# A change to a kernel

A Trainium2 kernel in raw Bass. Each change is traced through the code before it is run; then its result is given, and at the end why.

## The inputs

From the reference program:

~~~python
kernel_name = 'mk_seq_preln_d1_jaxref_r8_1f655e'
_drawn_inputs = setup_inputs
def setup_inputs(seed: int=0):
    np.random.seed(seed)
    _w = jnp.asarray
    def _L0_attn_setup():
        import jax, jax.numpy as jnp
        import numpy as np
        B, T, D, H = (4, 256, 128, 16)
        HD = D // H
        EPS = 1e-05
        NEG = 10000000000.0
        key = jax.random.key(seed)
        k1, k2, k3 = jax.random.split(key, 3)
        return {'target': jax.random.normal(k1, (B, T, D), dtype=jnp.float32), 'w_qkv': jax.random.normal(k2, (D, 3 * D), dtype=jnp.float32) * 0.02, 'w_proj': jax.random.normal(k3, (D, D), dtype=jnp.float32) * (0.02 / np.sqrt(24.0)), 'b_proj': jnp.zeros((D,), dtype=jnp.float32), 'ln_gamma': jnp.ones((D,), dtype=jnp.float32), 'ln_beta': jnp.zeros((D,), dtype=jnp.float32)}
    _L0_attn_in = _L0_attn_setup()
    def _L0_ffn_setup():
        import jax, jax.numpy as jnp
        import numpy as np
        D_MODEL = 128
        D_HIDDEN = 512
        NUM_BANKS = 16
        NUM_SELECTED = 2
        key = jax.random.key(seed)
        ks = jax.random.split(key, 7)
        s = 0.02
        return {'tensor': jax.random.normal(ks[0], (4, 128, D_MODEL), dtype=jnp.float32), 'Wr': jax.random.normal(ks[1], (D_MODEL, NUM_BANKS), dtype=jnp.float32) * s, 'br': jnp.zeros((NUM_BANKS,), dtype=jnp.float32), 'W1': jax.random.normal(ks[2], (NUM_BANKS, D_MODEL, D_HIDDEN), dtype=jnp.float32) * s, 'b1': jnp.zeros((NUM_BANKS, D_HIDDEN), dtype=jnp.float32), 'W2': jax.random.normal(ks[3], (NUM_BANKS, D_HIDDEN, D_MODEL), dtype=jnp.float32) * s, 'b2': jnp.zeros((NUM_BANKS, D_MODEL), dtype=jnp.float32)}
    _L0_ffn_in = _L0_ffn_setup()
    _d = {'L0_attn_target': _L0_attn_in['target'], 'L0_attn_w_qkv': _L0_attn_in['w_qkv'], 'L0_attn_w_proj': _L0_attn_in['w_proj'], 'L0_attn_b_proj': _L0_attn_in['b_proj'], 'L0_attn_ln_gamma': _L0_attn_in['ln_gamma'], 'L0_attn_ln_beta': _L0_attn_in['ln_beta'], 'L0_ffn_Wr': _L0_ffn_in['Wr'], 'L0_ffn_br': _L0_ffn_in['br'], 'L0_ffn_W1': _L0_ffn_in['W1'], 'L0_ffn_b1': _L0_ffn_in['b1'], 'L0_ffn_W2': _L0_ffn_in['W2'], 'L0_ffn_b2': _L0_ffn_in['b2']}
    _x0 = _d['L0_attn_target']
    _d['L0_attn_target'] = jax.random.normal(jax.random.fold_in(jax.random.key(seed), 1), (8, 512, 128), dtype=_x0.dtype)
    del _x0
    return _d
def setup_inputs(seed=0):
    import zlib
    import numpy as np
    out = dict(_drawn_inputs(seed))
    spreads = {'L0_attn_b_proj': (0.0, 0.1),
     'L0_attn_ln_gamma': (1.0, 0.2),
     'L0_attn_ln_beta': (0.0, 0.1),
     'L0_ffn_br': (0.0, 0.8),
     'L0_ffn_b1': (0.0, 0.8),
     'L0_ffn_b2': (0.0, 0.8)}
    factors = {'L0_attn_w_qkv': 8.0,
     'L0_attn_w_proj': 8.0,
     'L0_ffn_Wr': 7.653,
     'L0_ffn_W1': 8.0,
     'L0_ffn_W2': 8.0}
    for name, (base, spread) in spreads.items():
        noise = np.random.default_rng([zlib.crc32(name.encode()), seed]).standard_normal(out[name].shape)
        drawn = base * np.exp(spread * noise) if base else spread * noise
        out[name] = jnp.asarray(drawn.astype(out[name].dtype))
    for name, factor in factors.items():
        out[name] = (out[name] * factor).astype(out[name].dtype)
    return out
~~~

## The kernel

This version passes the check below. Parts that the changes do not touch are left out, as marked.

~~~python
from contextlib import ExitStack
import concourse.bass as bass
from concourse import mybir
F32 = mybir.dt.float32
BF16 = mybir.dt.bfloat16
I32 = mybir.dt.int32
U32 = mybir.dt.uint32
ALU = mybir.AluOpType
ACT = mybir.ActivationFunctionType
AX = mybir.AxisListType
P = 128
EPS = 1e-5
# ... lines 13 to 20 left out
EXTRA = {
# ... lines 22 to 33 left out
    (2, 3): [("SCATTER0", -2)],
    (2, 4): [("LN2N", -1), ("KOUT", 2), ("SCATTER1", -2)],
    (2, 5): [("X1", -1), ("STA", 2)],
# ... lines 37 to 47 stand in the diff
    E, _, HID = w1.shape
    H, HD, G = 16, D // 16, 4
    HH = H // 2
    NT = T // P
    NS = H // G
    ROWS = T * B + P
    TILES = (2 * B * T + E * (P - 1)) // P
    TILES += TILES % 2
    HC = HID // P
    RW = D + 2
    KQ = 9 * HD
    MROW = 96
    SCALE = float(HD) ** -0.5
    assert D == P and NT == 4 and NS == 4 and B % 2 == 0
    routed = nc.dram_tensor("routed_rows", [E * ROWS + P, RW], F32).ap()
# ... lines 63 to 67 left out
    with ctx:
        def sb(name, shape, dt=F32):
            return ctx.enter_context(nc.sbuf_tensor(name, shape, dt))
        def sem(name):
            return ctx.enter_context(nc.semaphore(name))
# ... lines 73 to 75 left out
        before = sb("before", [P, P], BF16)
# ... lines 77 to 84 left out
        w_raw = sb("w_raw", [P, 3 * D])
        wq_p = sb("wq_p", [P, D])
        wk_p = sb("wk_p", [P, D])
        wp = sb("wp", [P, D])
        wr = sb("wr", [P, E])
        brb = sb("brb", [P, E])
# ... lines 91 to 99 stand in the diff
        parts = [sb(f"parts{i}", [P, 3, T], BF16) for i in range(2)]
        resid = sb("resid", [P, T])
        qs = sb("qs", [P, 2, H, T], BF16)
        ks = sb("ks", [P, 2, H, T], BF16)
# ... lines 104 to 113 left out
        xr = sb("xr", [P, NT, D])
        xnr = sb("xnr", [P, NT, D])
# ... lines 116 to 124 left out
        rows = [[sb(f"rows{i}{c}", [P, NT, RW]) for c in range(2)] for i in range(2)]
# ... lines 126 to 146 left out
        nt_f = sb("nt_f", [P, E])
        cum3 = sb("cum3", [P, E, E])
        cum = sb("cum", [P, E])
# ... lines 150 to 166 stand in the diff
        OFF = [0, G * 512, G * 896, G * 1152]
        QN = [T - P * k for k in range(NT)]
        prob_of = [pr[:, OFF[k]:OFF[k] + G * QN[k]].rearrange("p (h q) -> p h q", h=G) for k in range(NT)]
        pU = ctx.enter_context(nc.psum_tensor("pU", [P, 2, 2, 512], F32))
        pS = ctx.enter_context(nc.psum_tensor("pS", [P, 2, 512], F32))
        pO = ctx.enter_context(nc.psum_tensor("pO", [P, 512], F32))
        pM = ctx.enter_context(nc.psum_tensor("pM", [P, 512], F32))
# ... lines 174 to 180 stand in the diff
        s_w1 = sem("w1_in")
        s_w2 = sem("w2_in")
        s_wperm = sem("q_k_weights_ordered")
        s_b1 = sem("b1_turned")
        s_x = [sem(f"x_in{i}") for i in range(2)]
        s_stat = [sem(f"ln{k}_stats") for k in range(3)]
        s_mv = [sem(f"ln{k}_mean_var") for k in range(3)]
        s_coef = [sem(f"ln{k}_coef") for k in range(3)]
        s_norm = [sem(f"ln{k}_normed") for k in range(3)]
# ... lines 190 to 199 left out
        s_qout = sem("q_parts_out")
        s_kout = sem("k_parts_out")
# ... lines 202 to 209 left out
        s_mr = [sem(f"maxima_in_stack{i}") for i in range(2)]
        s_s = sem("bank_scores")
# ... lines 212 to 227 left out
        s_r = sem("router_product")
        s_lg = sem("router_steps")
        s_le = sem("router_exp")
        s_cp = sem("prefix_product")
        s_cs = sem("place_steps")
# ... lines 233 to 245 stand in the diff
        s_y = sem("y_product")
        s_yb = sem("y_bias")
        s_yi = sem("y_rows_known")
        s_yg = sem("y_gated")
        s_ys = [sem(f"y_stored{i}") for i in range(2)]
        s_fin = [sem(f"results_in{i}") for i in range(B)]
# ... lines 252 to 254 left out
        def due(n):
            return max(n, 0) if isinstance(n, int) else n
        def held(eng, n):
            if isinstance(n, int):
                return due(n)
            n = eng.to_reg(n)
            eng.wait_ge(s_const, 1)
            return n
# ... lines 263 to 287 left out
                            do(name, i, g)
                    elif has(0):
                        do(name, i, g)
# ... lines 291 to 309 stand in the diff
                                 q_parts[q, i, half][None, :, :].to_broadcast([3, HD, HH * T])).then_inc(s_st[half], 16)
# ... lines 311 to 322 stand in the diff
                        sp.wait_ge(s_norm[0], held(sp, n + 1))
                        sp.dma_start(xn_store[n].rearrange("(i p) d -> p i d", p=P), xn[:, :, :]).then_inc(s_xout, 16)
                    elif name == "RELOAD":
# ... lines 326 to 328 left out
                        sp.dma_start(xr[:, :, :], x_in[n].rearrange("(i p) d -> p i d", p=P)).then_inc(s_re, 16)
                        sp.dma_start(xnr[:, :, :], xn_store[n].rearrange("(i p) d -> p i d", p=P)).then_inc(s_re, 16)
                    elif name == "QOUT":
# ... lines 332 to 334 left out
                        sp.dma_start(q_parts[pb].rearrange("i g d (h t) -> (g d h) i t", t=T), parts[0][:, :, :]).then_inc(s_qout, 16)
                    elif name == "KOUT":
                        n = b + k
                        sp.wait_ge(s_lo, held(sp, 2 * n + 2))
                        for half in range(2):
                            sp.dma_start(k_parts[pb, half].rearrange("j d (h t) -> (d h) j t", t=T),
                                         parts[1][64 * half:64 * half + 64, :, :]).then_inc(s_kout, 16)
# ... lines 342 to 345 left out
                    elif name == "M":
                        n1 = 4 * b + (4 + g - 1)
                        q, gm = (g - 1) % 2, (g - 1) % 4
                        pq = (pb + 1) % 2 if g else pb
                        sp.wait_ge(s_nmT, held(sp, n1 + 1))
                        if not isinstance(b, int) or n1 >= 2:
                            sp.wait_ge(s_mr[q], held(sp, 8 * (n1 - q)))
                        sp.dma_start(qs[MROW:MROW + 3, pq, G * gm:G * gm + G, :], nmT[q][:, :]).then_inc(s_mr[q], 16)
                    elif name == "STORE1":
                        n = b + k
                        sp.wait_ge(s_x1, held(sp, 2 * n + 2))
                        sp.dma_start(x1[:, 4 * n:4 * n + 4, :] if isinstance(n, int) else x1[:, bass.ds(4 * n, 4), :],
# ... lines 358 to 375 stand in the diff
                sp.wait_ge(s_sc[q], held(sp, 16 * 2 * NT * B // 2))
            sp.wait_ge(s_pad, held(sp, 16 * (E + 1)))
            sp.wait_ge(s_tb, TB_END)
            def load_rows(t, q):
                if not isinstance(t, int) or t >= XG:
                    sp.wait_ge(s_yg, held(sp, t - XG + 1))
                    sp.wait_ge(s_yi, held(sp, t - XG + 1))
                at = sp.value_load(table[0:1, 1, t:t + 1] if isinstance(t, int) else table[0:1, 1, bass.ds(t, 1)],
                                   min_val=0, max_val=E * ROWS)
                sp.dma_start(xg[q][:, :], routed[bass.ds(at, P), :]).then_inc(s_g[q], 16)
            for t in range(XG):
# ... lines 387 to 390 left out
            for q in range(2):
                sp.wait_ge(s_ys[q], held(sp, 16 * TILES // 2))
# ... lines 393 to 398 left out
            sp.wait_ge(s_out, 16 * B)
        @block.gpsimd
        def _(pool):
# ... lines 402 to 408 left out
            pool.iota(iota_i[:, E:2 * E], pattern=[[ROWS, E]], base=0, channel_multiplier=0).then_inc(s_pc, 1)
            pool.iota(iota_i[:, 2 * E:2 * E + NT], pattern=[[2 * P, NT]], base=0, channel_multiplier=2).then_inc(s_pc, 1)
            pool.iota(iota_i[:, 3 * E:3 * E + 1], pattern=[[0, 1]], base=0, channel_multiplier=1).then_inc(s_pc, 1)
            pool.memset(pad_rows[:, 0:D], 0.0).then_inc(s_pc, 1)
            pool.memset(pad_rows[:, D:D + 1], float(SKIP)).then_inc(s_pc, 1)
            pool.memset(pad_rows[:, D + 1:D + 2], 0.0).then_inc(s_pc, 1)
# ... lines 415 to 431 left out
            def step(b, pb, has):
                def do(name, k, g):
# ... lines 434 to 450 left out
                    elif name in ("Q2", "K2"):
                        n, c = b + k, int(name == "K2")
                        pool.wait_ge(s_mid, held(pool, 2 * n + c + 1))
                        pool.tensor_tensor(parts[c][:, 2, :], resid[:, :], parts[c][:, 1, :], ALU.subtract).then_inc(s_lo, 1)
                    elif name in ("LN1C", "LN2C", "LN3C"):
                        n, j = b + k, int(name[2]) - 1
                        pool.wait_ge(s_mv[j], held(pool, n + 1))
                        pool.wait_ge(s_norm[j], held(pool, n))
                        pool.tensor_scalar(veps[:, j, :], mv[:, j, :, 1], EPS, None, ALU.add).then_inc(s_coef[j], 1)
                        pool.wait_ge(s_coef[j], held(pool, 4 * n + 1))
                        pool.tensor_tensor(rstd[:, j, :], veps[:, j, :], neg_half[:, :], ALU.pow).then_inc(s_coef[j], 1)
                        pool.wait_ge(s_coef[j], held(pool, 4 * n + 2))
# ... lines 463 to 468 stand in the diff
                        pool.tensor_tensor(xnr[:, :, :], xnr[:, :, :], bprojb[:, None, :].to_broadcast([P, NT, D]), ALU.add).then_inc(s_xb, 1)
                        pool.tensor_tensor(xr[:, :, :], xr[:, :, :], betab[:, None, :].to_broadcast([P, NT, D]), ALU.add).then_inc(s_xb, 1)
                    elif name == "X1":
                        n = b + k
                        pool.wait_ge(s_norm[1], held(pool, n + 1))
                        pool.tensor_tensor(z[:, :, :], z[:, :, :], gammab[:, None, :].to_broadcast([P, NT, D]), ALU.mult).then_inc(s_x1, 1)
                        pool.wait_ge(s_x1, held(pool, 2 * n + 1))
                        pool.wait_ge(s_xb, held(pool, 2 * n + 2))
                        pool.wait_ge(s_norm[2], held(pool, n))
                        pool.wait_ge(s_x1d, held(pool, 16 * n))
                        pool.tensor_tensor(x1w[:, :, :], z[:, :, :], xr[:, :, :], ALU.add).then_inc(s_x1, 1)
                    elif name.startswith("SCATTER"):
                        n, q = b + k, pb
                        pool.wait_ge(s_cs, held(pool, CS * n + 6))
                        pool.wait_ge(s_row, held(pool, n + 1))
                        i, c = divmod(int(name[-1]), 2)
# ... lines 485 to 490 stand in the diff
                pool.wait_ge(s_yg, held(pool, t + 1))
                pool.wait_ge(s_yi, held(pool, t + 1))
                pool.indirect_dma_start(results[:, :], bass.IndirectOffsetOnAxis(ap=ydest[q][:, 0:1], axis=0), yg[q][:, :], None,
                                        bounds_check=2 * B * T - 1, oob_is_err=False).then_inc(s_ys[q], 16)
            with pool.Fori(0, TILES, 2) as t:
                store(t, 0)
# ... lines 497 to 510 stand in the diff
                        slot, i = 4 * b + g, k
                        kb, h = ([(0, j) for j in range(4)] + [(1, j) for j in range(4)] + [(2, 0), (2, 2), (3, 0)])[i]
                        nh = [1, 1, 2, 4][kb]
                        if h == 0:
                            act.wait_ge(s_pv, due(4 * slot - 3 + kb))
                        act.wait_ge(s_s, 11 * slot + i + 1)
                        act.activation(prob_of[kb][:, h:h + nh, :],
                                       pS[:, (g + i) % 2, 0:nh * QN[kb]].rearrange("p (h q) -> p h q", h=nh),
                                       ACT.Exp, scale=SCALE).then_inc(s_e, 1)
                    elif name == "OE":
                        slot = 4 * b + (g - 1)
                        act.wait_ge(s_pv, 4 * slot + 4)
                        act.wait_ge(s_nt, due(slot))
                        act.copy(oT[:, :], pO[:, :]).then_inc(s_oT, 1)
                    elif name == "M":
                        n1, q = 4 * b + (4 + g - 1), (g - 1) % 2
                        act.wait_ge(s_mt, n1 + 1)
                        act.wait_ge(s_mr[q], due(8 * (n1 - q)))
                        act.copy(nmT[q][:, :], pMb[0:3 * G, 0:T]).then_inc(s_nmT, 1)
                    elif name == "X":
                        act.wait_ge(s_xt, n + 1)
                        act.wait_ge(s_vmm, due(n - 1))
                        act.copy(xnT[pb][:, :], pM[:, :]).then_inc(s_xnT, 1)
# ... lines 534 to 540 stand in the diff
                        act.wait_ge(s_res, 2 * n + c + 1)
                        act.copy(parts[c][:, 1, :], resid[:, :]).then_inc(s_mid, 1)
                    elif name == "V":
                        q = (pb + 1) % 2
                        act.wait_ge(s_vmm, n + 1)
                        act.wait_ge(s_pv, due(16 * (n - 1)))
                        act.copy(va[q][:, :, :, 0:HD], pM[:, :].rearrange("p (i h d) -> p i h d", i=NT, h=H)).then_inc(s_v, 1)
                    elif name == "LN1N":
                        act.wait_ge(s_xt, due(n))
                        act.wait_ge(s_xout, due(16 * n))
                        norm(0, n, xn, xin[pb])
                    elif name == "LN2N":
# ... lines 553 to 559 stand in the diff
                    elif name == "A":
                        act.wait_ge(s_at, n + 1)
                        act.wait_ge(s_pj, due(n))
# ... lines 563 to 584 stand in the diff
                if not isinstance(t, int) or t >= 2:
                    act.wait_ge(s_ys[q % 2], due(8 * (t - q % 2)))
                act.activation(yg[q % 2][:, :], yb[q % 2][:, :], ACT.Identity, scale=xg[q][:, D + 1:D + 2]).then_inc(s_yg, 1)
            act.wait_ge(s_tb, TB_END)
            tile(0, 0)
            for t in range(1, XG):
                tile(t, t)
                gate(t - 1, t - 1)
            with act.Fori(XG, TILES, XG) as t:
                for q in range(XG):
                    tile(t + q, q)
                    gate(t + (q - 1), (q - 1) % XG)
            gate(TILES - 1, XG - 1)
        @block.tensor
        def _(pe):
# ... lines 600 to 605 left out
            pe.wait_ge(*last_left(s_b1, 1))
            pe.transpose(pM[:, 0:E * HC], b1row[:, :], ident[0:E * HC, 0:E * HC]).then_inc(s_b1t, 1)
            pe.wait_ge(s_zero, 1)
# ... lines 609 to 613 left out
            def step(b, pb, has):
                if has(0):
                    last_use[0] = (s_v, b + 1)
                def pv(slot, j, gm, kb, pvp):
                    pe.wait_ge(s_sel, 4 * slot + kb + 1)
                    if kb == 0:
                        pe.wait_ge(s_oT, due(slot))
# ... lines 621 to 624 left out
                def do(name, k, g):
                    n = b + k
                    if name == "S":
                        slot, i = 4 * b + g, k
                        if i == 0:
                            pe.wait_ge(s_mr[g % 2], due(8 * (slot - g % 2) + 16))
                        pe.wait_ge(s_e, due(11 * slot + i - 1))
# ... lines 632 to 637 left out
                        last.then_inc(s_s, 1)
                    elif name == "U":
# ... lines 640 to 643 left out
                        pe.wait_ge(s_red, due(6 * slot + u - 1))
# ... lines 645 to 681 left out
                    elif name == "X":
                        pe.wait_ge(s_norm[0], n + 1)
                        pe.wait_ge(*last_left(s_xnT, n + 1))
                        turn(lambda i: xn[:, i, :], s_xt)
                    elif name in ("Q", "K"):
# ... lines 687 to 689 left out
                        pe.matmul(pM[:, :], (wk_p if c else wq_p)[:, :], xnT[pb][:, :], start=True, stop=True).then_inc(s_qk, 1)
# ... lines 691 to 706 left out
                    elif name == "T":
                        pe.wait_ge(s_norm[2], n + 1)
                        pe.wait_ge(*last_left(s_tT, n + 1))
                        turn(lambda i: rows[pb][0][:, i, 0:D], s_tt)
                    elif name == "R":
# ... lines 712 to 715 left out
                        last.then_inc(s_r, 1)
                    elif name == "C":
                        pe.wait_ge(s_lg, LG * n + 11)
                        pe.wait_ge(*last_left(s_cs, CS * n + 2))
                        for i in range(NT):
                            pe.matmul(pM[:, i * E:(i + 1) * E], before[:, :], hotb[:, i, :], start=(i == 0), stop=False, skip_group_check=True)
                            for j in range(i):
                                pe.matmul(pM[:, i * E:(i + 1) * E], onesb[:, :], hotb[:, j, :], start=False, stop=False, skip_group_check=True)
                        for j in range(NT):
                            last = pe.matmul(pM[:, NT * E:(NT + 1) * E], onesb[:, :], hotb[:, j, :], start=False, stop=(j == NT - 1), skip_group_check=True)
                        last.then_inc(s_cp, 1)
                walk(has, do)
            steps(pe, step)
            pe.wait_ge(s_tb, TB_COLS)
            pe.wait_ge(*last_use[0])
            for j in range(2):
                last = pe.matmul(pM[0:1, j * P:(j + 1) * P], tv[:, 4 + j:5 + j], ident[:, :], start=True, stop=True)
            last.then_inc(s_tm, 1)
# ... lines 734 to 741 stand in the diff
                pe.transpose(pM[:, 0:P], xg[q][:, 0:D], ident[:, :]).then_inc(s_gt, 1)
            def first(t, q):
                pe.wait_ge(s_gT, t + 1)
                pe.wait_ge(s_wc, t + 1)
                if not isinstance(t, int) or t >= 2:
# ... lines 747 to 757 stand in the diff
                    pe.wait_ge(s_yb, due(t - 1))
                for c in range(HC):
                    last = pe.matmul(pS[:, q % 2, 0:D], hid[q % 2][:, c, :], w2s[:, bass.ds(e, 1), c, :].rearrange("p e m -> p (e m)"), start=(c == 0), stop=(c == HC - 1))
                last.then_inc(s_y, 1)
# ... lines 762 to 798 stand in the diff
                    if name == "U":
                        u, slot, q = k, 4 * b + (4 + g), g % 2
                        if u == 0:
                            dve.wait_ge(s_spl, due(4 * slot - 4))
# ... lines 803 to 805 left out
                        if kind == 0:
                            last = dve.tensor_reduce(nmax[q][:, 3, hs], pU[:, u % 2, :, :], AX.X, ALU.max, negate=True)
                        elif kind == 1:
                            dve.tensor_reduce(nmax[q][:, 2, hs], pU[:, u % 2, :, 0:3 * P], AX.X, ALU.max, negate=True)
# ... lines 810 to 813 left out
                    elif name == "N":
# ... lines 815 to 819 left out
                        if gm == 0:
                            dve.wait_ge(s_at, due((b if g else b - 1) - 1))
                        dve.tensor_tensor(on[q][:, :, 32 * gm:32 * gm + 32].rearrange("p i (h d) -> p i h d", h=G), o4[:, :, :, 0:HD],
                                          rsum[:, :, :, None].to_broadcast([P, NT, G, HD]), ALU.mult).then_inc(s_n, 1)
                    elif name in ("Q", "K"):
# ... lines 825 to 827 left out
                        dve.tensor_tensor(resid[:, :], pM[:, :], parts[c][:, 0, :], ALU.subtract).then_inc(s_res, 1)
                    elif name in ("LN1S", "LN2S", "LN3S"):
                        j = int(name[2]) - 1
                        if j == 0:
                            src = xin[pb]
                            dve.wait_ge(s_x[pb], due(8 * (n - pb) + 16))
# ... lines 834 to 839 left out
                        dve.wait_ge(s_mv[j], due(n))
# ... lines 841 to 843 left out
                        dve.wait_ge(s_coef[j], held(dve, 4 * n))
                        dve.wait_ge(s_stat[j], held(dve, n + 1))
# ... lines 846 to 851 stand in the diff
                        dve.wait_ge(s_x1, due(2 * n))
                        dve.tensor_tensor(z[:, :, :], pM[:, :].rearrange("p (i d) -> p i d", i=NT), xnr[:, :, :], ALU.add).then_inc(s_z, 1)
# ... lines 854 to 860 stand in the diff
                        dve.tensor_reduce(lmax[:, :], logit[:, :, :], AX.X, ALU.max, negate=True).then_inc(s_lg, 1)
                        dve.wait_ge(s_lg, a + 2)
                        dve.tensor_tensor(lsub[:, :, :], logit[:, :, :], lmax[:, :, None].to_broadcast([P, NT, E]), ALU.add).then_inc(s_lg, 1)
                    elif name == "TOP":
                        a = LG * n
                        dve.wait_ge(s_le, n + 1)
                        dve.tensor_reduce(psum_[:, :], pe_[:, :, :], AX.X, ALU.add).then_inc(s_lg, 1)
# ... lines 868 to 870 left out
                        dve.tensor_tensor(prob[:, :, :], pe_[:, :, :], prec[:, :, None].to_broadcast([P, NT, E]), ALU.mult).then_inc(s_lg, 1)
# ... lines 872 to 882 left out
                        for c in range(2):
                            last = dve.tensor_tensor(hot[:, c, :, :], iota_e[:, None, :].to_broadcast([P, NT, E]),
# ... lines 885 to 896 stand in the diff
                        dve.tensor_tensor(base[:, :], pM[:, NT * E:(NT + 1) * E], base[:, :], ALU.add).then_inc(s_cs, 1)
                        dve.wait_ge(s_cs, a + 2)
                        for c in range(2):
                            last = dve.tensor_tensor(picked[:, c, :, :], place[:, :, :], hot[:, c, :, :], ALU.mult)
                        last.then_inc(s_cs, 1)
# ... lines 902 to 908 stand in the diff
                            last = dve.tensor_scalar(rows[q][c][:, :, D], res_row[:, :], float(c), None, ALU.add)
# ... lines 910 to 915 stand in the diff
            link = [0]
            def chain(ins):
                link[0] += 1
                ins.then_inc(s_tb, 1)
                dve.wait_ge(s_tb, link[0])
            chain(dve.tensor_copy(pad_at[:, :], base[0:1, :]))
            assert link[0] == TB_PAD
            chain(dve.tensor_tensor(cnt[:, :], base[:, :], region[:, :], ALU.subtract))
            chain(dve.tensor_scalar(cnt_i[:, :], cnt[:, :], float(P - 1), None, ALU.add))
            chain(dve.tensor_scalar(nt_i[:, :], cnt_i[:, :], 7, None, ALU.arith_shift_right))
            chain(dve.tensor_copy(nt_f[:, :], nt_i[:, :]))
            chain(dve.tensor_tensor(cum3[:, :, :], upto[:, :, :], nt_f[:, None, :].to_broadcast([P, E, E]), ALU.mult))
            chain(dve.tensor_reduce(cum[:, :], cum3[:, :, :], AX.X, ALU.add))
            chain(dve.tensor_scalar(done[:, :], cum[:, :], tile_no[:, 0:1], None, ALU.is_le))
            chain(dve.tensor_reduce(tv[:, 0:1], done[:, :], AX.X, ALU.add))
            chain(dve.tensor_tensor(skipped[:, :], done[:, :], nt_f[:, :], ALU.mult))
            chain(dve.tensor_reduce(tv[:, 1:2], skipped[:, :], AX.X, ALU.add))
            chain(dve.tensor_tensor(tv[:, 2:3], tile_no[:, :], tv[:, 1:2], ALU.subtract))
            chain(dve.tensor_scalar(tv[:, 3:4], tv[:, 0:1], float(E), float(P), ALU.is_lt, ALU.mult))
            chain(dve.tensor_tensor(tv[:, 2:3], tv[:, 2:3], tv[:, 3:4], ALU.mult))
            chain(dve.tensor_scalar(tv[:, 4:5], tv[:, 0:1], float(E - 1), None, ALU.min))
# ... lines 937 to 988 stand in the diff
                dve.wait_ge(s_f1, n + 1)
                dve.wait_ge(s_x1d, 16 * B)
                dve.tensor_tensor(x1[:, NT * n:NT * n + NT, :], x1[:, NT * n:NT * n + NT, :], fin[:, n, :, 0, :], ALU.add).then_inc(s_f2, 1)
# ... lines 992 to 1007 left out
~~~

## The check

Each version is built for the chip and then run in the instruction-level simulator with its race detector on. The run must end, and the outputs must be finite and agree with the reference within bounds. A version can fail by a data race, a semaphore race, a deadlock, NaN or inf, wrong values, a read of memory that it has not written, or a refusal by the build. The simulator fills memory that was never written with NaN and refuses most reads of bytes that still belong to an earlier tile. The race detector takes semaphore waits and drains, with what follows from them, as order. Queue order serves between TensorE's matmuls and transposes, except in the row-tile case below; on another engine it does not order a compute instruction's write after an earlier compute instruction's read, whatever the distance. It also counts as data races, when nothing orders them, two engines on one PSUM bank and 32-partition quadrant, reads included; two matmuls from different row tiles of one tiling mode into one bank and quadrant; and two Pool instructions in which different Q7 cores both read or both write the same 16 partitions, the cores being counted from each operand's start partition. A wait on an engine's compute instruction covers its earlier compute instructions. Most reads of SBUF or PSUM bytes last written under another tensor's name are refused, padding included.

## Change 1, to the kernel above

~~~diff
--- before.py
+++ after.py
@@ -37,11 +37,11 @@
     (2, 6): [("SCATTER2", -2)],
     (3, 0): [("LN3S", -1), ("SCATTER3", -2)],
     (3, 1): [("STORE1", -1), ("SCATTER4", -2)],
-    (3, 2): [("LN3C", -1)],
-    (3, 3): [("SCATTER5", -2)],
-    (3, 4): [("LN3N", -1), ("SCATTER6", -2)],
+    (3, 2): [("LN3C", -1), ("SCATTER5", -2)],
+    (3, 3): [("SCATTER6", -2)],
+    (3, 4): [("LN3N", -1), ("SCATTER7", -2)],
     (3, 5): [("V", 1)],
-    (3, 6): [("SCATTER7", -2)],
+    (3, 6): [("LEFT", -2)],
 }
 def moe_block(nc, x_in, w_qkv, w_proj, b_proj, gamma, beta, w_r, b_r, w1, b1, w2, b2, out):
     B, T, D = x_in.shape
@@ -91,9 +91,8 @@
         gammab = sb("gammab", [P, D])
         betab = sb("betab", [P, D])
         bprojb = sb("bprojb", [P, D])
-        b1T = sb("b1T", [P, E * HC])
         b1row = sb("b1row", [E * HC, P])
-        w1s = sb("w1s", [P, E, HID])
+        w1s = sb("w1s", [P, E, HID + HC])
         xin = [sb(f"xin{i}", [P, NT, D]) for i in range(2)]
         xn = sb("xn", [P, NT, D])
         xnT = [sb(f"xnT{i}", [P, T]) for i in range(2)]
@@ -150,17 +149,22 @@
         done = sb("done", [P, E])
         skipped = sb("skipped", [P, E])
         tv = sb("tv", [P, 6])
+        table_f = sb("table_f", [1, 2, P])
         table = sb("table", [1, 2, P], I32)
         pad_at = sb("pad_at", [1, E], I32)
         pad_rows = sb("pad_rows", [P, RW])
         XG = 4
         xg = [sb(f"xg{i}", [P, RW]) for i in range(XG)]
         xgT = [sb(f"xgT{i}", [P, P]) for i in range(2)]
-        w1c = [parts[i][:, :, :].rearrange("p c t -> p (c t)").bitcast(F32)[:, 0:HID] for i in range(2)]
+        w1c = ([parts[i][:, :, :].rearrange("p c t -> p (c t)").bitcast(F32)[:, 0:HID + HC] for i in range(2)]
+               + [rows[i][0][:, :, :].rearrange("p i r -> p (i r)")[:, 0:HID + HC] for i in range(2)])
+        b2c = [buf[:, 0, :] for buf in (xr, xnr, z)] + [resid[:, 0:D]]
         hid = [xnT[i][:, :].rearrange("p (c s) -> p c s", c=HC) for i in range(2)]
         yb = [sb(f"yb{i}", [P, D]) for i in range(2)]
         yg = [sb(f"yg{i}", [P, D]) for i in range(2)]
         ydest = [sb(f"ydest{i}", [P, 1], U32) for i in range(2)]
+        def hidden(c, q):
+            return pU[:, q % 2, 1, 0:P] if c == HC - 1 else pU[:, q % 2, 0, c * P:(c + 1) * P]
         w2s = qs[:, :, :, :].rearrange("p a h t -> p (a h t)").bitcast(F32).rearrange("p (e c m) -> p e c m", e=E, c=HC)
         b2b = pr[:, 0:E * D].rearrange("p (e m) -> p e m", e=E)
         fin = ks[:, :, :, :].rearrange("p a h t -> p (a h t)").bitcast(F32).rearrange("p (n i c d) -> p n i c d", n=B, i=NT, c=2)
@@ -174,7 +178,8 @@
         pMb = pM[:, :].bitcast(BF16)
         s_pc = sem("const_steps")
         s_const = sem("const_made")
-        s_dz = sem("stacks_zeroed")
+        s_zk = sem("k_stacks_padded")
+        s_zq = sem("q_stacks_padded")
         s_b1t = sem("b1_product")
         s_zero = sem("zeroed")
         s_w = sem("small_weights_in")
@@ -233,13 +238,14 @@
         s_sc = [sem(f"scattered{i}") for i in range(2)]
         LG, CS, ST = 11, 7, 16 * 4
         s_tb = sem("table_steps")
-        TB_PAD, TB_COLS, TB_END = 1, 16, 17
+        TB_PAD, TB_COLS, TB_END = 1, 16, 20
         s_tm = sem("table_product")
         s_pad = sem("padding_stored")
         s_g = [sem(f"rows_in{i}") for i in range(XG)]
         s_gt = sem("rows_turned")
         s_gT = sem("xgT_ready")
         s_wc = sem("w1_of_tile")
+        s_bc = sem("b2_of_tile")
         s_h = sem("hidden_product")
         s_ha = sem("hidden_act")
         s_hv = sem("hidden_act_vector")
@@ -291,19 +297,22 @@
         block = ctx.enter_context(nc.Block())
         @block.sync
         def _(sp):
-            w_cols = w_qkv
-            small = [(w_raw[:, :], w_cols), (wp[:, :], w_proj), (wr[:, :], w_r),
+            small = [(w_raw[:, :], w_qkv), (wp[:, :], w_proj), (wr[:, :], w_r),
                      (brb[:, :], b_r.partition_broadcast(P)), (gammab[:, :], gamma.partition_broadcast(P)),
                      (betab[:, :], beta.partition_broadcast(P)), (bprojb[:, :], b_proj.partition_broadcast(P)),
                      (b1row[:, :], b1.rearrange("e (c p) -> (e c) p", p=P))]
+            for n in range(2):
+                sp.dma_start(xin[n][:, :, :], x_in[n].rearrange("(i p) d -> p i d", p=P)).then_inc(s_x[n], 16)
             for dst, src in small:
                 sp.dma_start(dst, src).then_inc(s_w, 16)
-            sp.wait_ge(s_zero, 1)
             def stack(n, q, half):
                 sp.wait_ge(s_qout, held(sp, 16 * n + 16))
                 sp.wait_ge(s_kout, held(sp, 32 * n + 32))
                 sp.wait_ge(s_s, held(sp, 44 * (n - 2) + 22 * (half + 1)))
                 sp.wait_ge(s_st[half], held(sp, ST * n))
+                if isinstance(n, int) and n < 2:
+                    sp.wait_ge(s_zk, 2 * n + 2)
+                    sp.wait_ge(s_zq, n + 1)
                 heads = slice(HH * half, HH * half + HH)
                 for i in range(3):
                     sp.dma_start(qs[3 * HD * i:3 * HD * (i + 1), q, heads, :],
@@ -311,12 +320,22 @@
                 sp.dma_start(ks[0:KQ, q, heads, :],
                              k_parts[q, half].rearrange("j d n -> (j d) n")[None, :, :].to_broadcast([3, 3 * HD, HH * T]))\
                     .then_inc(s_st[half], 16)
+            def second_weights():
+                sp.wait_ge(s_s, 11 * NS * B)
+                for q in range(2):
+                    sp.wait_ge(s_mr[q], 16 * NS * B // 2)
+                for e in range(0, E, 4):
+                    sp.dma_start(w2s[:, e:e + 4, :, :].rearrange("p e c m -> p (e c) m"),
+                                 w2[e:e + 4].rearrange("e (c p) m -> p (e c) m", p=P)).then_inc(s_w2, 16)
             def step(b, pb, has):
+                if isinstance(b, int) and b == B:
+                    second_weights()
                 def do(name, k, g):
                     if name == "LOADX":
                         n, q = b + k, (pb + k) % 2
-                        if not isinstance(n, int) or n >= 2:
-                            sp.wait_ge(s_norm[0], held(sp, n - 1))
+                        if isinstance(n, int) and n < 2:
+                            return
+                        sp.wait_ge(s_norm[0], held(sp, n - 1))
                         sp.dma_start(xin[q][:, :, :], x_in[n].rearrange("(i p) d -> p i d", p=P)).then_inc(s_x[q], 16)
                     elif name == "X":
                         n = b + k
@@ -358,18 +377,12 @@
                                      x1w[:, :, :]).then_inc(s_x1d, 16)
                 walk(has, do)
             steps(sp, step)
-            sp.wait_ge(s_s, 11 * NS * B)
-            for q in range(2):
-                sp.wait_ge(s_mr[q], held(sp, 16 * NS * B // 2))
-            for e in range(0, E, 4):
-                sp.dma_start(w2s[:, e:e + 4, :, :].rearrange("p e c m -> p (e c) m"),
-                             w2[e:e + 4].rearrange("e (c p) m -> p (e c) m", p=P)).then_inc(s_w2, 16)
             sp.wait_ge(s_pv, 4 * NS * B)
             sp.dma_start(b2b, b2.rearrange("e m -> (e m)").partition_broadcast(P).rearrange("p (e m) -> p e m", e=E))\
                 .then_inc(s_w2, 16)
             sp.dma_start(routed[E * ROWS:E * ROWS + P, :], pad_rows[:, :]).then_inc(s_pad, 16)
             sp.wait_ge(s_tb, TB_PAD)
-            for e in range(E):
+            for e in range(0, E, 2):
                 at = sp.value_load(pad_at[0:1, e:e + 1], min_val=0, max_val=(e + 1) * ROWS - P)
                 sp.dma_start(routed[bass.ds(at, P), :], pad_rows[:, :]).then_inc(s_pad, 16)
             for q in range(2):
@@ -463,6 +476,10 @@
                         pool.tensor_tensor(nmr0[:, j, :], mv[:, j, :, 0], rstd[:, j, :], ALU.mult).then_inc(s_coef[j], 1)
                         pool.wait_ge(s_coef[j], held(pool, 4 * n + 3))
                         pool.tensor_scalar(nmr[:, j, :], nmr0[:, j, :], -1.0, None, ALU.mult).then_inc(s_coef[j], 1)
+                        if j == 0 and isinstance(n, int) and n < 2:
+                            pool.wait_ge(s_coef[j], 4 * n + 4)
+                            pool.memset(qs[64:P, n, :, :].rearrange("p h t -> p (h t)").bitcast(F32), 0.0).then_inc(s_zq, 1)
+                            pool.wait_ge(s_zq, n + 1)
                     elif name == "XB":
                         n = b + k
                         pool.wait_ge(s_re, held(pool, 32 * n + 32))
@@ -485,6 +502,9 @@
                         pool.indirect_dma_start(
                             routed[:, :], bass.IndirectOffsetOnAxis(ap=dest[q][:, c, i:i + 1], axis=0),
                             rows[q][c][:, i, :], None).then_inc(s_sc[q], 16)
+                    elif name == "LEFT":
+                        n = b + k
+                        pool.wait_ge(s_sc[pb], held(pool, 64 * (n - pb) + 128))
                 walk(has, do)
             steps(pool, step)
             def store(t, q):
@@ -497,14 +517,15 @@
                 store(t + 1, 1)
         @block.scalar
         def _(act):
-            for e in range(0, E, 4):
-                act.dma_start(w1s[:, e:e + 4, :], w1[e:e + 4].rearrange("e p h -> p e h")).then_inc(s_w1, 16)
             def norm(j, n, dst, src):
                 act.wait_ge(s_coef[j], 4 * n + 4)
                 for i in range(NT):
                     last = act.activation(dst[:, i, :], src[:, i, :], ACT.Identity, bias=nmr[:, j, i:i + 1], scale=rstd[:, j, i:i + 1])
                 last.then_inc(s_norm[j], 1)
             def step(b, pb, has):
+                if isinstance(b, int) and b == 0:
+                    for e in range(0, E, 4):
+                        act.dma_start(w1s[:, e:e + 4, 0:HID], w1[e:e + 4].rearrange("e p h -> p e h")).then_inc(s_w1, 16)
                 def do(name, k, g):
                     n = b + k if isinstance(k, int) else None
                     if name == "S":
@@ -534,7 +555,8 @@
                     elif name in ("Q", "K"):
                         c = int(name == "K")
                         act.wait_ge(s_qk, 2 * n + c + 1)
-                        act.wait_ge([s_qout, s_kout][c], due([16, 32][c] * n))
+                        parts_out, each = [(s_qout, 16), (s_kout, 32)][c]
+                        act.wait_ge(parts_out, due(each * n))
                         act.copy(parts[c][:, 0, :], pM[:, :]).then_inc(s_hi, 1)
                     elif name in ("Q2", "K2"):
                         c = int(name == "K2")
@@ -553,7 +575,8 @@
                         norm(1, n, z, z)
                     elif name == "LN3N":
                         q = (pb + 1) % 2
-                        act.wait_ge(s_sc[q], due(64 * (n - q)))
+                        if isinstance(n, int):
+                            act.wait_ge(s_sc[q], due(64 * (n - q)))
                         norm(2, n, rows[q][0][:, :, 0:D], x1w)
                         act.wait_ge(s_norm[2], n + 1)
                         act.copy(rows[q][1][:, :, 0:D], rows[q][0][:, :, 0:D]).then_inc(s_row, 1)
@@ -563,22 +586,24 @@
                         act.copy(aT[:, :], pM[:, :]).then_inc(s_aT, 1)
                     elif name == "T":
                         act.wait_ge(s_tt, n + 1)
-                        act.wait_ge(s_r, due(n))
                         act.copy(tT[:, :], pM[:, :]).then_inc(s_tT, 1)
                     elif name == "TOP":
                         act.wait_ge(s_lg, LG * n + 3)
                         act.activation(pe_[:, :, :], lsub[:, :, :], ACT.Exp).then_inc(s_le, 1)
                 walk(has, do)
             steps(act, step)
+            act.wait_ge(s_tb, TB_PAD)
+            for e in range(1, E, 2):
+                at = act.value_load(pad_at[0:1, e:e + 1], min_val=0, max_val=(e + 1) * ROWS - P)
+                act.dma_start(routed[bass.ds(at, P), :], pad_rows[:, :]).then_inc(s_pad, 16)
             act.wait_ge(s_b1, 1)
             def tile(t, q):
-                e = act.value_load(table[0:1, 0, t:t + 1] if isinstance(t, int) else table[0:1, 0, bass.ds(t, 1)], min_val=0, max_val=E - 1)
                 act.wait_ge(s_h, t + 1)
                 if not isinstance(t, int) or t >= 2:
                     act.wait_ge(s_y, due(t - 1))
-                for c in range(2):
-                    last = act.activation(hid[q % 2][:, c, :], pU[:, q % 2, 0, c * P:(c + 1) * P], ACT.Relu,
-                                          bias=b1T[:, bass.ds(e * HC + c, 1)])
+                for c in range(HC - 1):
+                    last = act.activation(hid[q % 2][:, c, :], hidden(c, q), ACT.Relu,
+                                          bias=w1c[q][:, HID + c:HID + c + 1])
                 last.then_inc(s_ha, 1)
             def gate(t, q):
                 act.wait_ge(s_yb, t + 1)
@@ -734,8 +759,10 @@
             pe.wait_ge(s_tb, TB_END)
             pe.wait_ge(s_w1, 16 * 4)
             pe.wait_ge(s_w2, 16 * 5)
-            def expert(t):
-                return pe.value_load(table[0:1, 0, t:t + 1] if isinstance(t, int) else table[0:1, 0, bass.ds(t, 1)], min_val=0, max_val=E - 1)
+            def experts(t):
+                word = pe.value_load(table[0:1, 0, t:t + 1] if isinstance(t, int) else table[0:1, 0, bass.ds(t, 1)],
+                                     min_val=0, max_val=E ** 4 - 1)
+                return [(word // E ** j) % E for j in range(XG)]
             def turn_rows(t, q):
                 pe.wait_ge(s_g[q], due(4 * (t - q) + 16))
                 pe.wait_ge(s_gT, due(t))
@@ -747,11 +774,10 @@
                     pe.wait_ge(s_ha, due(t - 1))
                     pe.wait_ge(s_hv, due(t - 1))
                 for c in range(HC):
-                    last = pe.matmul(pU[:, q % 2, c // 2, (c % 2) * P:(c % 2 + 1) * P], w1c[q % 2][:, c * P:(c + 1) * P],
+                    last = pe.matmul(hidden(c, q), w1c[q][:, c * P:(c + 1) * P],
                                      xgT[q % 2][:, :], start=True, stop=True)
                 last.then_inc(s_h, 1)
-            def second(t, q):
-                e = expert(t)
+            def second(t, q, e):
                 pe.wait_ge(s_ha, t + 1)
                 pe.wait_ge(s_hv, t + 1)
                 if not isinstance(t, int) or t >= 2:
@@ -762,37 +788,40 @@
             turn_rows(0, 0)
             first(0, 0)
             turn_rows(1, 1)
+            e = experts(0)
             for t in range(XG):
                 turn_rows(t + 2, (t + 2) % XG)
                 first(t + 1, (t + 1) % XG)
-                second(t, t)
+                second(t, t, e[t])
             with pe.Fori(XG, TILES - XG, XG) as t:
+                e = experts(t)
                 for q in range(XG):
                     turn_rows(t + (q + 2), (q + 2) % XG)
                     first(t + (q + 1), (q + 1) % XG)
-                    second(t + q, q)
+                    second(t + q, q, e[q])
+            e = experts(TILES - XG)
             for t in range(TILES - XG, TILES):
                 if t + 2 < TILES:
                     turn_rows(t + 2, (t + 2) % XG)
                 if t + 1 < TILES:
                     first(t + 1, (t + 1) % XG)
-                second(t, t % XG)
+                second(t, t % XG, e[t % XG])
         @block.vector
         def _(dve):
-            dve.memset(pO[:, :], 0.0)
             for tile_ in va:
                 dve.memset(tile_[:, :, :, HD:HD + 1], 1.0)
-            for stack in (qs, ks):
-                dve.memset(stack[64:P, :, :, :].rearrange("p a h t -> p (a h t)").bitcast(F32), 0.0).then_inc(s_dz, 1)
-            dve.wait_ge(s_dz, 2)
-            dve.memset(ks[MROW:MROW + 3, :, :, :].rearrange("p a h t -> p (a h t)"), 1.0).then_inc(s_zero, 1)
+            dve.memset(pO[:, :], 0.0).then_inc(s_zero, 1)
             dve.wait_ge(s_w, 16 * 8)
             for j, w in enumerate((wq_p, wk_p)):
                 dve.tensor_copy(w[:, :].rearrange("p (g d h) -> p g d h", g=2, d=HD),
                                 w_raw[:, j * D:(j + 1) * D].rearrange("p (g h d) -> p g d h", g=2, h=HH)).then_inc(s_wperm, 1)
             dve.wait_ge(s_b1t, 1)
-            dve.tensor_copy(b1T[:, :], pM[:, 0:E * HC]).then_inc(s_b1, 1)
+            dve.tensor_copy(w1s[:, :, HID:HID + HC], pM[:, 0:E * HC].rearrange("p (e c) -> p e c", e=E)).then_inc(s_b1, 1)
             dve.wait_ge(s_const, 1)
+            def pad_k(q):
+                dve.memset(ks[64:P, q, :, :].rearrange("p h t -> p (h t)").bitcast(F32), 0.0).then_inc(s_zk, 1)
+                dve.wait_ge(s_zk, 2 * q + 1)
+                dve.memset(ks[MROW:MROW + 3, q, :, :].rearrange("p h t -> p (h t)"), 1.0).then_inc(s_zk, 1)
             def step(b, pb, has):
                 def do(name, k, g):
                     n = b + k
@@ -846,6 +875,8 @@
                         for i in range(NT):
                             last = dve.bn_aggr(mv[:, j, i, :], stats[:, j, i, :])
                         last.then_inc(s_mv[j], 1)
+                        if j == 0 and isinstance(n, int) and n < 2:
+                            pad_k(n)
                     elif name == "PROJ":
                         dve.wait_ge(s_pj, n + 1)
                         dve.wait_ge(s_xb, 2 * n + 1)
@@ -854,7 +885,6 @@
                     elif name == "R":
                         a = LG * n
                         dve.wait_ge(s_r, n + 1)
-                        dve.wait_ge(s_cs, due(CS * n))
                         dve.tensor_tensor(logit[:, :, :], pM[:, 0:NT * E].rearrange("p (i e) -> p i e", i=NT),
                                           brb[:, None, :].to_broadcast([P, NT, E]), ALU.add).then_inc(s_lg, 1)
                         dve.wait_ge(s_lg, a + 1)
@@ -885,12 +915,10 @@
                                                      top_f[:, :, c:c + 1].to_broadcast([P, NT, E]), ALU.is_equal)
                         last.then_inc(s_lg, 1)
                         dve.wait_ge(s_lg, a + 10)
-                        dve.wait_ge(s_cp, due(n))
                         dve.tensor_tensor(hotb[:, :, :], hot[:, 0, :, :], hot[:, 1, :, :], ALU.add).then_inc(s_lg, 1)
                     elif name == "C":
                         a, q = CS * n, pb
                         dve.wait_ge(s_cp, n + 1)
-                        dve.wait_ge(s_cs, due(a))
                         dve.tensor_tensor(place[:, :, :], pM[:, 0:NT * E].rearrange("p (i e) -> p i e", i=NT),
                                           base[:, None, :].to_broadcast([P, NT, E]), ALU.add).then_inc(s_cs, 1)
                         dve.wait_ge(s_cs, a + 1)
@@ -902,7 +930,8 @@
                         dve.wait_ge(s_cs, a + 3)
                         dve.tensor_reduce(dest_f[:, :, :], picked[:, :, :, :], AX.X, ALU.add).then_inc(s_cs, 1)
                         dve.wait_ge(s_cs, a + 4)
-                        dve.wait_ge(s_sc[q], due(64 * (n - q)))
+                        if isinstance(n, int):
+                            dve.wait_ge(s_sc[q], due(64 * (n - q)))
                         dve.tensor_copy(dest[q][:, :, :], dest_f[:, :, :]).then_inc(s_cs, 1)
                         for c in range(2):
                             dve.tensor_copy(rows[q][c][:, :, D + 1], top_v[:, :, c])
@@ -910,6 +939,7 @@
                         last.then_inc(s_cs, 1)
                         dve.wait_ge(s_cs, a + 6)
                         dve.tensor_scalar(res_row[:, :], res_row[:, :], float(2 * T), None, ALU.add).then_inc(s_cs, 1)
+                        dve.wait_ge(s_cs, a + 7)
                 walk(has, do)
             steps(dve, step)
             dve.wait_ge(s_cs, CS * B)
@@ -937,52 +967,68 @@
             chain(dve.scalar_tensor_tensor(out=tv[:, 5:6], in0=tv[:, 0:1], scalar=float(ROWS), in1=tv[:, 2:3], op0=ALU.mult, op1=ALU.add))
             assert link[0] == TB_COLS
             dve.wait_ge(s_tm, 1)
-            chain(dve.tensor_copy(table[:, :, :], pM[0:1, 0:2 * P].rearrange("p (j t) -> p j t", j=2)))
+            chain(dve.tensor_copy(table_f[:, :, :], pM[0:1, 0:2 * P].rearrange("p (j t) -> p j t", j=2)))
+            for d in (1, 2):
+                n = P - d
+                chain(dve.scalar_tensor_tensor(out=table_f[:, 0, 0:n], in0=table_f[:, 0, d:P], scalar=float(E ** d),
+                                               in1=table_f[:, 0, 0:n], op0=ALU.mult, op1=ALU.add))
+            chain(dve.tensor_copy(table[:, :, :], table_f[:, :, :]))
             assert link[0] == TB_END
             dve.wait_ge(s_w2, 16 * 5)
             dve.wait_ge(s_w1, 16 * 4)
-            def expert(t):
-                return dve.value_load(table[0:1, 0, t:t + 1] if isinstance(t, int) else table[0:1, 0, bass.ds(t, 1)], min_val=0, max_val=E - 1)
-            def rows_T(t, q):
+            def experts(t):
+                word = dve.value_load(table[0:1, 0, t:t + 1] if isinstance(t, int) else table[0:1, 0, bass.ds(t, 1)],
+                                      min_val=0, max_val=E ** 4 - 1)
+                return [(word // E ** j) % E for j in range(XG)]
+            def rows_T(t, q, e):
                 dve.wait_ge(s_gt, t + 1)
                 if not isinstance(t, int) or t >= 2:
                     dve.wait_ge(s_h, due(t - 1))
                 dve.tensor_copy(xgT[q % 2][:, :], pM[:, 0:P]).then_inc(s_gT, 1)
-                dve.tensor_copy(w1c[q % 2][:, :], w1s[:, bass.ds(expert(t), 1), :].rearrange("p e h -> p (e h)")).then_inc(s_wc, 1)
-            def act_half(t, q, e):
+                if not isinstance(t, int) or t >= XG:
+                    dve.wait_ge(s_ha, due(t - XG + 1))
+                    dve.wait_ge(s_hv, due(t - XG + 1))
+                    dve.wait_ge(s_yb, due(t - XG + 1))
+                dve.tensor_copy(w1c[q][:, :], w1s[:, bass.ds(e, 1), :].rearrange("p e h -> p (e h)")).then_inc(s_wc, 1)
+                dve.tensor_copy(b2c[q], b2b[:, bass.ds(e, 1), :].rearrange("p e m -> p (e m)")).then_inc(s_bc, 1)
+            def act_last(t, q):
                 dve.wait_ge(s_h, t + 1)
                 if not isinstance(t, int) or t >= 2:
                     dve.wait_ge(s_y, due(t - 1))
-                for c in range(2, HC):
-                    last = dve.tensor_scalar(hid[q % 2][:, c, :], pU[:, q % 2, 1, (c - 2) * P:(c - 1) * P],
-                                             b1T[:, bass.ds(e * HC + c, 1)], 0.0, ALU.add, ALU.max)
-                last.then_inc(s_hv, 1)
-            def bias(t, q, e):
+                c = HC - 1
+                dve.tensor_scalar(hid[q % 2][:, c, :], hidden(c, q),
+                                  w1c[q][:, HID + c:HID + c + 1], 0.0, ALU.add, ALU.max).then_inc(s_hv, 1)
+            def bias(t, q):
                 if not isinstance(t, int) or t >= 2:
                     dve.wait_ge(s_ys[q % 2], due(8 * (t - q % 2)))
                 dve.tensor_copy(ydest[q % 2][:, :], xg[q][:, D:D + 1]).then_inc(s_yi, 1)
                 dve.wait_ge(s_y, t + 1)
+                dve.wait_ge(s_bc, t + 1)
                 if not isinstance(t, int) or t >= 2:
                     dve.wait_ge(s_yg, due(t - 1))
-                dve.tensor_tensor(yb[q % 2][:, :], pS[:, q % 2, 0:D], b2b[:, bass.ds(e, 1), :].rearrange("p e m -> p (e m)"), ALU.add).then_inc(s_yb, 1)
-            rows_T(0, 0)
-            rows_T(1, 1)
-            act_half(0, 0, expert(0))
+                dve.tensor_tensor(yb[q % 2][:, :], pS[:, q % 2, 0:D], b2c[q], ALU.add).then_inc(s_yb, 1)
+            e = experts(0)
+            rows_T(0, 0, e[0])
+            rows_T(1, 1, e[1])
+            act_last(0, 0)
+            e = experts(2)
             for t in range(XG):
-                rows_T(t + 2, (t + 2) % XG)
-                act_half(t + 1, (t + 1) % XG, expert(t + 1))
-                bias(t, t, expert(t))
+                rows_T(t + 2, (t + 2) % XG, e[t])
+                act_last(t + 1, (t + 1) % XG)
+                bias(t, t)
             with dve.Fori(XG, TILES - XG, XG) as t:
+                e = experts(t + 2)
                 for q in range(XG):
-                    rows_T(t + (q + 2), (q + 2) % XG)
-                    act_half(t + (q + 1), (q + 1) % XG, expert(t + (q + 1)))
-                    bias(t + q, q, expert(t + q))
+                    rows_T(t + (q + 2), (q + 2) % XG, e[q])
+                    act_last(t + (q + 1), (q + 1) % XG)
+                    bias(t + q, q)
+            e = experts(TILES - XG + 2)
             for t in range(TILES - XG, TILES):
                 if t + 2 < TILES:
-                    rows_T(t + 2, (t + 2) % XG)
+                    rows_T(t + 2, (t + 2) % XG, e[t % XG])
                 if t + 1 < TILES:
-                    act_half(t + 1, (t + 1) % XG, expert(t + 1))
-                bias(t, t % XG, expert(t))
+                    act_last(t + 1, (t + 1) % XG)
+                bias(t, t % XG)
             for n in range(B):
                 dve.wait_ge(s_fin[n], 16)
                 dve.tensor_tensor(fin[:, n, :, 0, :], fin[:, n, :, 0, :], fin[:, n, :, 1, :], ALU.add).then_inc(s_f1, 1)
~~~

### Trace

1. Hunks in order.
- EXTRA: SCATTER5 to 7 move earlier; new Pool step LEFT at (3,6).
- `b1T` is removed; `w1s` widens to HID+HC = 516 columns.
- New `table_f`; `w1c` becomes four views (`parts[0..1]`, `rows[0..1][0]`); `b2c` views `xr`, `xnr`, `z`, `resid`; `hidden` remaps pU.
- `s_dz` becomes `s_zk`, `s_zq`; TB_END 20; new `s_bc`.
- SP: early x loads, pad waits in `stack`, `second_weights` at `b == B`, even pads only.
- Pool: `qs` memset after LN1C; LEFT wait.
- ACT: w1 load at `b == 0`; `s_sc` wait only for int n; `s_r` wait dropped; odd pads; three Relu chunks.
- PE: `experts` decodes a packed word.
- DVE: `pad_k`; `s_cs` and `s_cp` waits dropped; `a + 7` wait added; table packing; `rows_T`, `act_last`, `bias`.

2. Shapes. HC = 4, TILES = (8192 + 2032)//128 = 79, made 80. `parts[i]` holds 1536 bf16 = 768 fp32, above 516. `rows[i][0]` holds 4·130 = 520 fp32, above 516. `w1s` grows 256 bytes, `b1T` frees 256, `table_f` adds 1 KiB. The views keep their tensors' names.

3. Table count. The printed chain has 16 links up to TB_COLS: 15 above plus the `tv[:, 5:6]` link. Four more follow: copy, two packs, copy. That gives 20 = TB_END.

4. Packing. With d = 1, a1[t] = a[t] + 16·a[t+1]. With d = 2, a2[t] = a1[t] + 256·a1[t+2], so digits t..t+3, at most 65535, exact in fp32. Is the overlap of `in0` and `out` harmful? `in0` sits d elements above `out`, so an ascending stream reads each source before it is overwritten. The Trainium skill, page "VectorE: DVE Perf Modes", warns of wrong results on such overlap in the two-port mode, which is for single-source ops; this op has two tensor inputs. Both start at partition 0. Whether the builder accepts the overlap is not shown by the printed lines.

5. Digits used. PE `experts(0)`, loop t = 4..72, then `experts(76)`: tile t+q gets digit q. DVE `experts(2)` gives tiles 2..5 for `rows_T(t + 2)`; the last is `experts(78)` for tiles 78 and 79, reading entries up to 81, below 126. `tv[:, 4:5]` is clamped to 15 on all 128 partitions. The `//` and `%` on registers are new operations; the printed code does not show their lowering.

6. PSUM in the FFN. `hidden` puts chunks 0..2 in bank (q%2, 0), read by ACT, and chunk 3 in bank (q%2, 1), read by DVE. No bank is shared between readers. PE `first(t)` waits `s_ha`, `s_hv` ≥ t−1 before rewriting that parity. Each matmul of `first` has start and stop, and no sum of it spans two.

7. `w1c[q]`. Read by PE `first(t)` after `s_wc` ≥ t+1. ACT bias read follows `s_h` ≥ t+1, which follows `s_wc`; DVE `act_last` waits the same `s_h`. The rewrite at t+4 waits `s_ha`, `s_hv`, `s_yb` ≥ t+1 and `s_h` ≥ t+3. Deadlock test: `rows_T(4)` comes at t = 2 and needs `s_yb` ≥ 1, given by `bias(0)` earlier in the queue.

8. First writes to the new aliases. `w1c[2]` is `rows[0][0]`, read by scatter DMAs. `rows_T(2)` waits `s_gt` ≥ 3; `turn_rows` waited `s_g`, whose load SP issued after the full `s_sc` counts. Closed. `b2c` reuses `xr`, `xnr`, `z`, `resid`, last read by X1, PROJ, LN2N and Q2/K2 of batch 7. X1 precedes LN3, T, R and C of that batch, and `dve.wait_ge(s_cs, CS * B)` follows them. `bias` waits `s_bc` ≥ t+1 before reading. The bias columns of `w1s` are covered by ACT's `s_b1` wait, which lies upstream of `s_ha`; for tiles 0 to 3, DVE reads them after many later self-waits on `s_cs` and `s_tb`, which cover earlier DVE instructions.

9. Dropped waits in the router. DVE C ends with `s_cs` ≥ a+7, which equals CS·(n+1); R(n+1) and C(n+1) come later in the same queue, so both `s_cs` waits are already met. `s_cp` ≥ n was waited in C(n−1), before TOP(n) in the chain order. For ACT's write of `tT`: the PE R body is left out. PE T(n) waits `last_left`, the last reader of pM, and every pM use after R(n−1) follows DVE's read, which waited `s_r` ≥ n. Also `s_tt` ≥ n+1 is a wait on a later PE instruction and covers R(n−1) directly. Closed.

10. The `s_sc` waits for register n. Slot q takes 8 scatters, 128 per batch; 64·(n−q) = 128·(n−q)/2 covers batch n−2. LEFT at step b has n = b−2, parity pb, and waits 64·(b−2−pb)+128, all scatters of batch b−2. LN3N(−1) at step b writes `rows` of batch b−1 and needs batch b−3 landed, which LEFT waited at step b−1, position (3,6). ACT's `norm(2, n)` waits `s_coef[2]` from LN3C at (3,2) of step b, issued on Pool after that LEFT. Closed for LN3N. DVE C(n) writes `dest[q]` and columns D, D+1, after T(n), which waits `s_norm[2]` ≥ n+1 from that LN3N. Closed by the chain.

11. Is LEFT's value ambiguous? It is the total issued on that semaphore so far: SCATTER7(b−2) is at (3,4), and batch b scatters come two steps later. Only the full count meets it.

12. Padding. The DVE memsets of `ks[64:P, n]` and the Pool memset of `qs[64:P, n]` overlap the stack rows 64..71. `stack` waits `s_zk` ≥ 2n+2 and `s_zq` ≥ n+1 for int n < 2, so the DMAs follow. Pool's memset follows a wait on `s_coef` and is followed by one on `s_zq`, so the Q7 rule is met on both sides. The M DMA writes `qs[96:99, pq]`: it waits `s_nmT`, downstream of the U matmuls, which read the stacks. The U waits are left out. Whether batches 0 and 1 are traced with int n depends on `steps`, also left out; the LOADX code already tested `n >= 2` for int n.

13. `pO` memset now increments `s_zero`; `pe.wait_ge(s_zero, 1)` is unchanged and follows it.

14. `second_weights` at `b == B`. It needs `s_s` ≥ 352 and `s_mr` ≥ 256 each. S has slot 4b+g, ending at b = 7. M has n1 = 4b+3+g; n1 = 31 falls at b = 7, g = 0, and S(31) needs it. All are issued before step 8. Which b values `steps` passes as ints is left out; EXTRA uses offsets −1 and −2, so tail steps past 7 exist. `s_w2` still totals 5·16.

15. Pads. SP issues 1 + 8, ACT 8: 17·16 matches `16 * (E + 1)`. ACT reads `pad_at` after `s_tb` ≥ 1, which follows the Pool constants through DVE's `s_const`. Pads start at `base`, past the scattered rows. ACT no longer reads `table`.

16. x loads for n = 0, 1 move ahead and LOADX returns for them, so `s_x` counts stay. The w1 load writes columns 0:512, disjoint from the bias copy.

17. Weighing. No printed line shows a certain fault. The riskiest access is ACT's LN3N write of `rows[q][0]` in the register loop, closed by LEFT's `s_sc` wait ahead of LN3C. Remaining risks are the overlapped packing, register division, and unseen `steps`. The forecast is a pass.

Verdict before the run: it passes the check (chance of passing: 60 in 100).

### Result

The version passed the check.

## Why change 1 passed

A near version failed with a data race:

~~~text
PsumBankConflict: PSUM bank conflict (core 0): DVE READ(pU) and the earlier Activation READ(pU) both use PSUM bank 1, partitions 0-31, and nothing orders them: the earlier instruction is Activation instruction #607 and engine DVE is only synchronized with Activation instructions through #596.
Prior Instruction I-3799 : ACT Activation out=[dt.float32@xnT0_set+256:[[512, 128], [1, 128]]] in=[dt.float32@pU_set+512:[[2048, 128], [1, 128]], dt.float32@parts0_set+514:[[768, 128], [1, 1]], 1, 0] func=ActivationFunctionType.Relu  update:S[hidden_act]++1
[cut]
~~~

From that version to this one:

~~~diff
--- before.py
+++ after.py
@@ -164,4 +164,6 @@
         yg = [sb(f"yg{i}", [P, D]) for i in range(2)]
         ydest = [sb(f"ydest{i}", [P, 1], U32) for i in range(2)]
+        def hidden(c, q):
+            return pU[:, q % 2, 1, 0:P] if c == HC - 1 else pU[:, q % 2, 0, c * P:(c + 1) * P]
         w2s = qs[:, :, :, :].rearrange("p a h t -> p (a h t)").bitcast(F32).rearrange("p (e c m) -> p e c m", e=E, c=HC)
         b2b = pr[:, 0:E * D].rearrange("p (e m) -> p e m", e=E)
@@ -601,5 +603,5 @@
                     act.wait_ge(s_y, due(t - 1))
                 for c in range(HC - 1):
-                    last = act.activation(hid[q % 2][:, c, :], pU[:, q % 2, c // 2, (c % 2) * P:(c % 2 + 1) * P], ACT.Relu,
+                    last = act.activation(hid[q % 2][:, c, :], hidden(c, q), ACT.Relu,
                                           bias=w1c[q][:, HID + c:HID + c + 1])
                 last.then_inc(s_ha, 1)
@@ -773,5 +775,5 @@
                     pe.wait_ge(s_hv, due(t - 1))
                 for c in range(HC):
-                    last = pe.matmul(pU[:, q % 2, c // 2, (c % 2) * P:(c % 2 + 1) * P], w1c[q][:, c * P:(c + 1) * P],
+                    last = pe.matmul(hidden(c, q), w1c[q][:, c * P:(c + 1) * P],
                                      xgT[q % 2][:, :], start=True, stop=True)
                 last.then_inc(s_h, 1)
@@ -995,5 +997,5 @@
                     dve.wait_ge(s_y, due(t - 1))
                 c = HC - 1
-                dve.tensor_scalar(hid[q % 2][:, c, :], pU[:, q % 2, c // 2, (c % 2) * P:(c % 2 + 1) * P],
+                dve.tensor_scalar(hid[q % 2][:, c, :], hidden(c, q),
                                   w1c[q][:, HID + c:HID + c + 1], 0.0, ALU.add, ALU.max).then_inc(s_hv, 1)
             def bias(t, q):
~~~

The change moves a third Relu chunk to ScalarE (`for c in range(HC - 1)`) while VectorE keeps chunk 3. Under the old layout `pU[:, q % 2, c // 2, (c % 2) * P:(c % 2 + 1) * P]`, chunks 2 and 3 share bank (q%2, 1). Both engines start on `s_h` ≥ t+1, and no wait orders one after the other.

The near version shows this. The ScalarE Relu reads `pU_set+512` (bank 1, q%2 = 0), takes its bias at `parts0_set+514` = HID + 2, writes `xnT0_set+256` = 2·P, and increments `hidden_act`: it is chunk 2. The VectorE instruction itself is cut from the message, which names only its read of `pU`; in the printed expert loop the only VectorE read of `pU` is `act_last`, whose old index for c = 3 falls in the same bank.

The rule comes from the check and the message: two engines on one bank and quadrant conflict, reads included. The Trainium skill, page "PSUM — Partial Sum Buffer", agrees and reports the error on the chip for two readers, even at disjoint columns.

`hidden` keeps it right: chunks 0 to 2 fill 384 of 512 columns in bank (q%2, 0), and chunk 3 has bank (q%2, 1) alone. In the kernel before the change the old layout was safe because ScalarE read only `range(2)`. This version on a chip: not run.

The trace in hindsight. Step 6 decided it: ScalarE reads bank (q%2, 0), VectorE bank (q%2, 1).

Step 8 is right about the bias columns: `rows_T` waits `s_ha` only for t ≥ XG = 4, and for tiles 0 to 3 the step names VectorE's own waits on `s_cs` and `s_tb`, which in fact cover every tile. Its list of last readers is wrong for `z`: X1 reads `z` after LN2N, in the add of `z` and `xr` into `x1w`. The conclusion stands, because the step orders the reuse after X1.

Steps 9, 12 and 14 rested on left-out lines (`last_left`, the U waits, `steps`). The pass settles, for the build and simulator only, the overlapped packing of step 4, the register `//` and `%` of step 5, and the int batches of steps 12 and 14.

To carry over. When a change moves a chunk of a PSUM result from one reading engine to another, recompute the bank of every chunk and check that ScalarE and VectorE share no bank and quadrant unless a wait orders them; disjoint columns are not enough.
